# A change to a kernel

A Trainium2 kernel in raw Bass. Each change is traced through the code before it is run; then its result is given, and at the end why.

## The inputs

From the reference program:

~~~python
kernel_name = 'mk_macaron_d1_jaxref_r8_b5c540'
~~~

The reference program's inputs, by name, type and shape:

~~~text
L0_attn_hidden_states: float32 [2, 1024, 128]
L0_attn_in_proj_w: float32 [128, 512]
L0_attn_conv_w: float32 [256, 4]
L0_attn_conv_b: float32 [256]
L0_attn_x_proj_w: float32 [256, 96]
L0_attn_dt_proj_w: float32 [64, 256]
L0_attn_dt_bias: float32 [256]
L0_attn_A_log: float32 [256, 16]
L0_attn_D_param: float32 [256]
L0_attn_out_proj_w: float32 [256, 128]
L0_ffn_Wg: float32 [128, 8]
L0_ffn_bg: float32 [8]
L0_ffn_W1: float32 [8, 128, 512]
L0_ffn_b1: float32 [8, 512]
L0_ffn_W2: float32 [8, 512, 128]
L0_ffn_b2: float32 [8, 128]
L0_ffn_gamma: float32 [128]
L0_ffn_beta: float32 [128]
~~~

## The kernel

This version passes the check below. Parts that the changes do not touch are left out, as marked.

~~~python
from contextlib import ExitStack
import concourse.bass as bass
from concourse import mybir
F32 = mybir.dt.float32
F32R = mybir.dt.float32r
ALU = mybir.AluOpType
ACT = mybir.ActivationFunctionType
AX = mybir.AxisListType.X
P = 128
CT = 256
TT = CT // P
LAG = 4
# ... lines 13 to 17 left out
SPREAD = 2
BB = 3
HALF_LN2 = 0.34657359027997264
LEAD = 0.28174657258139
A1, A0 = 1.267423698171514, 1.1272198435930603
B1, B0 = -0.7712079220645582, 2.0020421682902847
def wait(eng, sem, value):
    if isinstance(value, int) and value <= 0:
        return
    eng.wait_ge(sem, value)
def macaron(nc, hidden, in_w, conv_w, conv_b, xp_w, dt_w, dt_b, a_log, d_par, out_w,
            Wg, bg, W1, b1, W2, b2, gamma, beta, cw_dram, out):
    NB, L, D = hidden.shape
    E, _, DFF = W1.shape
    M = DFF // P
    DI = in_w.shape[1] // 2
    H = DI // P
    NS = a_log.shape[1]
    KC = conv_w.shape[1]
# ... lines 37 to 44 left out
    ROWS = NB1 + 3 * H
    with ExitStack() as ctx:
        def sb(name, shape, dt=F32):
            return ctx.enter_context(nc.sbuf_tensor(name, shape, dt))
        def sem(name):
            return ctx.enter_context(nc.semaphore(name))
        def flat(ap):
            return ap.rearrange("p a b -> p (a b)")
        w1_hi = sb("w1_hi", [P, E, DFF], F32R)
        w1_lo = sb("w1_lo", [P, E, DFF], F32R)
        w2 = sb("w2", [P, E, M, D])
        wg_hi = sb("wg_hi", [P, E], F32R)
        wg_lo = sb("wg_lo", [P, E], F32R)
        win_hi = sb("win_hi", [P, 2 * DI], F32R)
        win_lo = sb("win_lo", [P, 2 * DI], F32R)
        xp_sb = sb("xp_sb", [P, H, R + 2 * NS])
        dtw_sb = sb("dtw_sb", [R, DI])
        wout_sb = sb("wout_sb", [P, H, D])
# ... lines 63 to 66 left out
        cols = sb("cols", [P, ROWS])
        convw_sb = sb("convw_sb", [P, H, KC])
        a_neg = sb("a_neg", [P, H, NS])
        ident = sb("ident", [P, P])
        pick = sb("pick", [2 * 2 * NS, 2 * NS], F32R)
        mhalf = sb("mhalf", [P, 2 * TT])
        rank = sb("rank", [P, 2 * TT, E])
        b1_col = cols[:, 0:NB1]
        convb_col = cols[:, NB1:NB1 + H]
        dtb_col = cols[:, NB1 + H:NB1 + 2 * H]
# ... lines 77 to 83 stand in the diff
        x_hi = sb("x_hi", [P, 2 * CT], F32R)
        x_lo = sb("x_lo", [P, 2 * CT], F32R)
        gated = sb("gated", [P, 2, 2 * CT])
        acc = sb("acc", [P, 2 * CT])
        on = xn
# ... lines 89 to 110 left out
        sp_bias = sb("sp_bias", [P, 3])
# ... lines 112 to 118 left out
        xpad = sb("xpad", [P, H, KC - 1 + CT])
        halo = sb("halo", [P, 2, H, KC - 1])
        u = sb("u", [P, H, CT])
        zs_next = sb("zs_next", [P, H, CT])
        z_tanh, x_tanh = gated[:, 0], gated[:, 1]
        zs = sb("zs", [P, H, CT])
        dt_low = flat(xm[:, :, :])[0:R]
        bc = sb("bc", [4 * NS, CT], F32R)
        dt = sb("dt", [P, H, CT])
        dtu = sb("dtu", [P, H, CT])
        decay = sb("decay", [P, NSLOT, H, CT])
        drive = sb("drive", [P, 2, H, CT])
        state = sb("state", [P, 2, H, CT])
        seen = sb("seen", [P, 2, H, CT])
# ... lines 133 to 145 stand in the diff
        ld_vec = sem("ld_vec")
        ld_mamba = sem("ld_mamba")
        consts_made = sem("consts_made")
        ident_made = sem("ident_made")
        pool_setup = sem("pool_setup")
# ... lines 151 to 157 stand in the diff
        x_turned = sem("x_turned")
        x_split = sem("x_split")
        logits_made = sem("logits_made")
        route = sem("route")
        tanhs = sem("tanhs")
# ... lines 163 to 170 left out
        out_turned = sem("out_turned")
# ... lines 172 to 192 left out
        dt_read = sem("dt_read")
        sp_act = sem("sp_act")
        sp_dve = sem("sp_dve")
        begun = sem("begun")
        bc_spread = sem("bc_spread")
        decay_made = sem("decay_made")
        drive_made = sem("drive_made")
        scanned = sem("scanned")
        seen_made = sem("seen_made")
        y_added = sem("y_added")
        carry_kept = sem("carry_kept")
        carry_moved = sem("carry_moved")
# ... lines 205 to 213 stand in the diff
        SPD = 6
        SPA = 5
        def parts(k):
            if not isinstance(k, int):
                return True, True
# ... lines 219 to 222 left out
        def chunk_ok(c):
            return not isinstance(c, int) or 0 <= c < CHUNKS
        def unit_ok(k):
            return not isinstance(k, int) or 0 <= k < UNITS
        def x_tile(k, j):
            at = TT * k + j if j < TT else TT * (k - LAG) + j - TT
            return xs[:, at, :] if isinstance(at, int) else xs[:, bass.ds(at, 1), :].rearrange("p a d -> p (a d)")
        def x_chunk(c):
            at = TT * c
            return xs[:, at:at + TT, :] if isinstance(at, int) else xs[:, bass.ds(at, TT), :]
# ... lines 233 to 238 left out
                body(k)
        def bc_wide(n, half):
            return bc_bank[n % BB][:, half * CT:(half + 1) * CT].rearrange(
                "p (a t) -> p a t", a=1).to_broadcast([P, H, CT])
# ... lines 243 to 262 stand in the diff
            def gates(k):
                t0, t1 = span(k)
                c0, c1 = t0 * P, t1 * P
                wait(sp, cwT_made, k + 1)
                sp.dma_start(cw_dram[:, c0:c1], cwT[:, c0:c1]).then_inc(cw_stored, 16)
                wait(sp, gate_done, E * k)
                sp.wait_ge(cw_stored, 16 * k + 16)
                for i in range(E // SPREAD):
                    e0, e1 = SPREAD * i, SPREAD * i + SPREAD
                    src = cw_dram[e0:e1, c0:c1].rearrange("(a e) c -> a e c", a=1).to_broadcast([P, SPREAD, c1 - c0])
                    sp.dma_start(cwB[:, e0:e1, c0:c1], src).then_inc(cw_spread[i], 16)
            def store(q, b):
                rows_out = out[b].rearrange("(q p) d -> p q d", p=P)
                if isinstance(q, int):
                    c = NB * q + b
                    dst, src = rows_out[:, TT * q:TT * q + TT, :], xs[:, TT * c:TT * c + TT, :]
                else:
                    to = sp.snap(TT * q)
                    at = sp.snap(TT * NB * q + TT * b)
                    dst, src = rows_out[:, bass.ds(to, TT), :], xs[:, bass.ds(at, TT), :]
                sp.wait_ge(ffn2_added, NB * q + b + 1)
                sp.dma_start(dst, src).then_inc(stored, 16)
            for k in range(LAG + 1):
                gates(k)
            with sp.Fori(0, (CHUNKS - LAG - 1) // NB) as q:
                for b in range(NB):
                    gates(NB * q + LAG + 1 + b)
                    store(q, b)
            for c in range((CHUNKS - LAG - 1) // NB * NB, CHUNKS):
                if c + LAG + 1 < UNITS:
                    gates(c + LAG + 1)
                store(c // NB, c % NB)
            sp.wait_ge(stored, 16 * CHUNKS)
        @block.gpsimd
        def _(pool):
# ... lines 298 to 300 left out
            g.affine_select(out=ident[:, :], in_=ident[:, :], compare_op=ALU.not_equal, fill=1.0, base=0,
                            pattern=[[-1, P]], channel_multiplier=1).then_inc(ident_made, 1)
            g.memset(mhalf[:, :], -0.5)
            for i, value in enumerate((HALF_LN2, A1, B1)):
                g.memset(sp_bias[:, i:i + 1], value)
# ... lines 306 to 312 left out
            def add_state(c, n):
                pool.wait_ge(seen_made, NS * c + n + 1)
                if n == 0:
                    wait(pool, carry_moved, 2 * c)
                    pool.wait_ge(begun, 2 * c + 1)
                else:
                    pool.wait_ge(y_added, NS * c + n)
                g.tensor_tensor(flat(y_acc[:, :, :]), flat(y_acc[:, :, :]), flat(seen[:, n % 2]),
                                ALU.add).then_inc(y_added, 1)
                g.tensor_copy(carry_new[:, :, n:n + 1], state[:, n % 2, :, CT - 1:CT]).then_inc(carry_kept, 1)
            def add_expert(k, e):
                t0, t1 = span(k)
                c0, c1 = t0 * P, t1 * P
# ... lines 326 to 331 stand in the diff
                    g.tensor_tensor(acc[:, c0:c1], acc[:, c0:c1], gated[:, e % 2, c0:c1], ALU.add).then_inc(acc_added, 1)
            def out_affine(k):
                t0, t1 = span(k)
                pool.wait_ge(ln_o, 4 * k + 4)
# ... lines 336 to 339 left out
                g.tensor_tensor(on[:, t0:t1], on[:, t0:t1], gb, ALU.mult).then_inc(affine, 1)
                pool.wait_ge(affine, 2 * k + 1)
                g.tensor_tensor(on[:, t0:t1], on[:, t0:t1], bb, ALU.add).then_inc(affine, 1)
            def k_is0(k):
                return isinstance(k, int) and k == 0
# ... lines 345 to 351 stand in the diff
                    if e == 3 and unit_ok(k - 1):
                        out_affine(k - 1)
                for e in range(E):
# ... lines 355 to 360 stand in the diff
                        for n in N_OF[e]:
                            if n >= 1:
                                add_state(c2, n - 1)
                    if e == 3 and unit_ok(k + 1):
# ... lines 365 to 368 left out
        def _(dve):
# ... lines 370 to 374 left out
            def split(hi, lo, src):
                v.tensor_copy(hi, src).then_inc(split_made, 1)
                n_split[0] += 1
                dve.wait_ge(split_made, n_split[0])
                v.tensor_tensor(lo, src, hi.bitcast(F32), ALU.subtract).then_inc(split_made, 1)
                n_split[0] += 1
            def carry_wait():
                v.memset(spare[:, :], 0.0)
            def ln_stats(src, tiles, st, done, count):
                carry_wait()
                for j in tiles:
                    last = v.bn_stats(st[:, j, :], src(j))
# ... lines 387 to 389 left out
            def ln_moments(tiles, st, mv, ve, done, count):
# ... lines 391 to 395 left out
                v.tensor_scalar(ve[:, t0:t1], mv[:, t0:t1, 1:2].rearrange("p a b -> p (a b)"), EPS_LN, None,
                                ALU.add).then_inc(done, 1)
            def ln_apply(src, dst, tiles, mv, rs, done):
                for j in tiles:
                    last = v.tensor_scalar(dst[:, j, :], src(j), mv[:, j, 0:1], rs[:, j:j + 1],
                                           ALU.subtract, ALU.mult)
                last.then_inc(done, 1)
# ... lines 403 to 408 stand in the diff
                ln_stats(lambda j: x_tile(k, j), tiles, f_st, ln_f, 4 * k)
                ln_moments(tiles, f_st, f_mv, f_ve, ln_f, 4 * k)
            def pre_apply(k):
                tiles = range(*span(k))
                dve.wait_ge(rstd_f, k + 1)
                wait(dve, x_turned, k)
                ln_apply(lambda j: x_tile(k, j), xn, tiles, f_mv, f_rs, ln_f)
            def pre_split(k):
                t0, t1 = span(k)
                c0, c1 = t0 * P, t1 * P
                dve.wait_ge(x_turned, k + 1)
                wait(dve, work_full, WORK * (k - 1) + E * M)
                if isinstance(k, int) and k == 0:
                    v.tensor_copy(x_hi[:, c0:c1], f_bank[:, c0:c1]).then_inc(x_split, 1)
                dve.wait_ge(x_split, 2 * k + 1)
                v.tensor_tensor(x_lo[:, c0:c1], f_bank[:, c0:c1], x_hi[:, c0:c1].bitcast(F32),
                                ALU.subtract).then_inc(x_split, 1)
            def router(k, i):
# ... lines 427 to 431 left out
                if i == 0:
                    dve.wait_ge(logits_made, k + 1)
                    bgw = bg_sb[:, :].rearrange("p (a e) -> p a e", a=1).to_broadcast([P, nt, E])
                    made = v.tensor_tensor(lg[:, cut], f_bank[:, t0 * E:t1 * E].rearrange("p (a e) -> p a e", e=E),
                                           bgw, ALU.add)
# ... lines 437 to 441 left out
                elif i == 2:
                    wait(dve, tanhs, k)
# ... lines 444 to 483 left out
                else:
                    wait(dve, cw_turned, k)
                    made = v.tensor_tensor(cw[:, cut], num[:, cut], wide(den), ALU.mult)
                made.then_inc(route, 1)
            def cw_copy(k):
# ... lines 489 to 491 left out
                wait(dve, cw_stored, 16 * k)
                wait(dve, out_turned, k)
                v.tensor_copy(cwT[:, c0:c1], f_bank[0:E, c0:c1]).then_inc(cwT_made, 1)
            def gate(k, e):
                t0, t1 = span(k)
                c0, c1 = t0 * P, t1 * P
                dve.wait_ge(work_full, WORK * k + E * M + e + 1)
                if e % SPREAD == 0:
                    dve.wait_ge(cw_spread[e // SPREAD], 16 * k + 16)
                wait(dve, acc_added, ADDS * k + (max(1, e - 2) if e >= 2 else 0))
                v.tensor_tensor(gated[:, e % 2, c0:c1], work[e % WB][:, c0:c1], cwB[:, e, c0:c1],
                                ALU.mult).then_inc(gate_done, 1)
            def out_norm(k):
                tiles = range(*span(k))
                dve.wait_ge(out_turned, k + 1)
# ... lines 507 to 512 left out
            def out_add(k):
                f1, f2 = parts(k)
                dve.wait_ge(affine, 2 * k + 2)
                if f1:
                    v.tensor_tensor(x_chunk(k), x_chunk(k), on[:, 0:TT], ALU.add).then_inc(ffn1_added, 1)
                if f2:
                    v.tensor_tensor(x_chunk(k - LAG), x_chunk(k - LAG), on[:, TT:2 * TT], ALU.add).then_inc(ffn2_added, 1)
# ... lines 520 to 525 left out
            def m_apply(c):
                dve.wait_ge(rstd_m, c + 1)
                wait(dve, dt_made, c)
                ln_apply(m_tile(c), xm, range(TT), m_mv, m_rs, ln_m)
            def m_split(c):
                dve.wait_ge(xm_turned, c + 1)
                wait(dve, inz_made, c)
                dve.wait_ge(xm_split, 2 * c + 1)
                v.tensor_tensor(xm_lo[:, :], m_bank[:, 0:CT], xm_hi[:, :].bitcast(F32), ALU.subtract).then_inc(xm_split, 1)
            def m_halo(c):
                dve.wait_ge(xpad_made, c + 1)
                v.tensor_copy(xpad[:, :, 0:KC - 1], halo[:, 0]).then_inc(halo_set, 1)
# ... lines 538 to 540 left out
                v.tensor_copy(halo[:, 1], xpad[:, :, CT:CT + KC - 1]).then_inc(halo_set, 1)
            def m_carry(c):
                dve.wait_ge(carry_kept, NS * c + NS)
                v.tensor_copy(carry[:, 0], carry[:, 1]).then_inc(carry_moved, 1)
                dve.wait_ge(carry_moved, 2 * c + 1)
                v.tensor_copy(carry[:, 1], carry_new[:, :, :]).then_inc(carry_moved, 1)
            def m_conv(c, routes=()):
                for t in range(KC - 1):
                    for step in routes[2 * t:2 * t + 1]:
                        router(*step)
                    dve.wait_ge(conv, KC * c + t + 1)
                    for h in range(H):
                        last = v.scalar_tensor_tensor(u[:, h], xpad[:, h, t:t + CT], convw_sb[:, h, t:t + 1],
                                                      u[:, h], ALU.mult, ALU.add)
                        if h == 0:
                            for step in routes[2 * t + 1:2 * t + 2]:
                                router(*step)
                    last.then_inc(conv, 1)
            def m_silu(c, of_z):
                if of_z:
                    dve.wait_ge(z_read, 2 * c + 2)
                else:
                    dve.wait_ge(x_tanhed, c + 1)
                a = flat((zs_next if of_z else u)[:, :, :])
                v.scalar_tensor_tensor(a, z_tanh if of_z else x_tanh, 1.0, a, ALU.add, ALU.mult).then_inc(silu, 1)
            def m_xdbl(c):
# ... lines 567 to 588 stand in the diff
                    dve.wait_ge(bc_spread, NS * c + n + 1)
                    if n == 0:
                        dve.wait_ge(sp_dve, SPD * c + SPD)
                    if n >= 2:
                        dve.wait_ge(scanned, NS * c + n - 1)
                    v.tensor_tensor(drive[:, n % 2], dtu[:, :, :], bc_wide(n, 0), ALU.mult).then_inc(drive_made, 1)
                for step in routes[0:1]:
                    router(*step)
                if n >= 1:
                    dve.wait_ge(scanned, NS * c + n)
                    wait(dve, y_added, NS * c + n - 2)
                    v.tensor_tensor(seen[:, (n - 1) % 2], state[:, (n - 1) % 2], bc_wide(n - 1, 1),
                                    ALU.mult).then_inc(seen_made, 1)
                for step in routes[1:2]:
                    router(*step)
                if n < NS:
                    dve.wait_ge(drive_made, NS * c + n + 1)
                    dve.wait_ge(decay_made, NS * c + n + 1)
                    wait(dve, carry_kept, NS * c + n - 1)
                    if n >= 2:
                        dve.wait_ge(seen_made, NS * c + n - 1)
                    if n == 0:
                        wait(dve, carry_moved, 2 * c)
                    for h in range(H):
                        last = v.tensor_tensor_scan(state[:, n % 2, h], decay[:, n % NSLOT, h], drive[:, n % 2, h],
                                                    carry[:, 0, h, n:n + 1], ALU.mult, ALU.add)
                        if h == 0:
                            for step in routes[2:3]:
                                router(*step)
                    last.then_inc(scanned, 1)
                for step in routes[3:]:
                    router(*step)
            def m_gate(c):
                dve.wait_ge(y_added, NS * c + NS)
                dve.wait_ge(begun, 2 * c + 2)
                v.tensor_tensor(flat(y_acc[:, :, :]), flat(y_acc[:, :, :]), flat(zs[:, :, :]), ALU.mult).then_inc(y_gated, 1)
            def m_add(c):
                dve.wait_ge(mamba_made, c + 1)
# ... lines 627 to 650 stand in the diff
            v.tensor_scalar(gamma_h[:, :], gamma_h[:, :], 0.5, None, ALU.mult).then_inc(scaled, 1)
            v.tensor_scalar(beta_h[:, :], beta_h[:, :], 0.5, None, ALU.mult).then_inc(scaled, 1)
# ... lines 653 to 660 stand in the diff
                c1, c2, c3 = k - 1, k - 2, k - 3
                for e in range(E):
                    routes = [(k, i) for i in ROUTES[e]] if unit_ok(k) and not (isinstance(k, int) and k == 0) else []
                    state_routes, other_routes = routes[:4], routes[4:]
                    if e == 5 and unit_ok(k):
                        cw_copy(k)
# ... lines 667 to 675 stand in the diff
                            router(*step)
                    if e == 0 and chunk_ok(c2):
                        m_halo(c2)
                        m_conv(c2, other_routes)
                    else:
                        if e == 2 and chunk_ok(c2):
                            m_silu(c2, True)
                        for step in other_routes:
                            router(*step)
                    if e == 1 and unit_ok(k - 1):
                        out_norm(k - 1)
                    if e == 2 and unit_ok(k - 1):
                        out_apply(k - 1)
# ... lines 689 to 706 stand in the diff
                        m_split(c1)
                    if unit_ok(k + 1):
                        if e == 3:
                            pre_norm(k + 1)
                        if e == 4:
                            pre_apply(k + 1)
                        if e == 6:
                            pre_split(k + 1)
                    if chunk_ok(c2):
                        for n in N_OF[e]:
                            m_state(c2, n)
            over_units(dve, body)
        @block.scalar
        def _(act):
            s = nc.scalar
            act.dma_start(gamma_h[:, :], gamma.rearrange("(a e) -> a e", a=1).to_broadcast([P, D])).then_inc(ld_mamba, 16)
            act.dma_start(beta_h[:, :], beta.rearrange("(a e) -> a e", a=1).to_broadcast([P, D])).then_inc(ld_mamba, 16)
# ... lines 724 to 740 stand in the diff
            def softmax_tanh(k):
                t0, t1 = span(k)
                act.wait_ge(route, ROUTE * k + 3)
                s.activation(ex[:, t0:t1], sh[:, t0:t1], ACT.Tanh, scale=0.5).then_inc(tanhs, 1)
            def m_xin(c):
# ... lines 746 to 754 stand in the diff
                last.then_inc(conv, 1)
            def m_zin(c):
                act.wait_ge(inz_made, c + 1)
                wait(act, begun, 2 * c)
                s.activation(flat(zs_next[:, :, :]), m_bank[:, :], ACT.Copy, scale=0.5).then_inc(z_read, 1)
                wait(act, acc_added, ADDS * (c + 2))
                s.activation(z_tanh, m_bank[:, :], ACT.Tanh, scale=0.5).then_inc(z_read, 1)
            def m_xtanh(c):
                act.wait_ge(conv, KC * c + KC)
                s.activation(x_tanh, flat(u[:, :, :]), ACT.Tanh).then_inc(x_tanhed, 1)
            def m_xdbl(c):
                act.wait_ge(xdbl_made, c + 1)
                s.activation(dt_low, m_bank[0:R, 0:CT], ACT.Copy).then_inc(xdbl_read, 1)
                wait(act, bc_spread, NS * c)
                s.activation(bc[0:2 * NS, :], m_bank[R:R + 2 * NS, 0:CT], ACT.Copy).then_inc(xdbl_read, 1)
            def m_pre(c):
# ... lines 771 to 784 stand in the diff
                f1, f2 = parts(c + 1)
                if f2:
# ... lines 787 to 799 stand in the diff
                    last = s.activation(y_acc[:, h], u[:, h], ACT.Copy, scale=dpar_col[:, h:h + 1])
                last.then_inc(begun, 1)
                s.activation(flat(zs[:, :, :]), flat(zs_next[:, :, :]), ACT.Copy).then_inc(begun, 1)
            def x_high(k):
# ... lines 804 to 806 left out
                wait(act, work_full, WORK * (k - 1) + E * M)
                s.activation(x_hi[:, c0:c1], f_bank[:, c0:c1], ACT.Copy).then_inc(x_split, 1)
            def m_high(c):
                act.wait_ge(xm_turned, c + 1)
# ... lines 811 to 816 stand in the diff
                for h in range(H):
# ... lines 818 to 841 stand in the diff
                    for n in range(2, N_HIGH):
                        decays(c2, n)
                if chunk_ok(c1):
                    m_high(c1)
                if chunk_ok(c2):
                    for n in range(N_HIGH, N_X):
                        decays(c2, n)
                if unit_ok(k + 1):
                    x_high(k + 1)
                if chunk_ok(c2):
                    for n in range(N_X, N_XIN):
                        decays(c2, n)
# ... lines 854 to 860 stand in the diff
        def _(pe):
            t = nc.tensor
            def three(dst, hi_w, lo_w, hi_x, lo_x):
                t.matmul(dst, hi_w, hi_x, start=True, stop=False)
                t.matmul(dst, hi_w, lo_x, start=False, stop=False)
                return t.matmul(dst, lo_w, hi_x, start=False, stop=True)
            def last_use(uses, i):
                return max(j for j in range(uses) if j % WB == i)
            def turn_x(k):
                pe.wait_ge(ln_f, 4 * k + 4)
                wait(pe, cwT_made, k)
                for j in range(*span(k)):
                    last = t.transpose(f_bank[:, j * P:(j + 1) * P], xn[:, j, :], ident[:, :])
                last.then_inc(x_turned, 1)
            def logits(k):
                pe.wait_ge(x_split, 2 * k + 2)
                for j in range(*span(k)):
                    xh, xl = x_hi[:, j * P:(j + 1) * P], x_lo[:, j * P:(j + 1) * P]
                    dst = f_bank[:, j * E:(j + 1) * E]
                    t.matmul(dst, xh, wg_hi[:, :], start=True, stop=False)
                    t.matmul(dst, xh, wg_lo[:, :], start=False, stop=False)
                    last = t.matmul(dst, xl, wg_hi[:, :], start=False, stop=True)
                last.then_inc(logits_made, 1)
            def turn_cw(k):
                pe.wait_ge(route, ROUTE * k + ROUTE)
                wait(pe, ln_o, 4 * k)
# ... lines 887 to 889 left out
            def w1(k, e, m):
# ... lines 891 to 895 left out
                if i < WB:
                    wait(pe, gate_done, E * (k - 1) + last_use(E, i) + 1)
                else:
                    pe.wait_ge(gelu_done, E * M * k + i - WB + 1)
# ... lines 900 to 902 left out
            def w2_(k, e):
                t0, t1 = span(k)
                c0, c1 = t0 * P, t1 * P
                if e < WB:
                    pe.wait_ge(gelu_done, E * M * k + last_use(E * M, e) + 1)
                else:
                    pe.wait_ge(gate_done, E * k + e - WB + 1)
                if isinstance(k, int) and k == 0 and e == 0:
                    pe.wait_ge(ld_w2, 16 * (E + 1))
# ... lines 912 to 915 left out
            def turn_out(k):
# ... lines 917 to 919 left out
                for j in range(*span(k)):
                    dst = f_bank[:, j * D:(j + 1) * D]
                    t.matmul(dst, acc[:, j * P:(j + 1) * P], ident[:, :], start=True, stop=False)
                    last = t.matmul(dst, cwT[:, j * P:(j + 1) * P], b2_sb[:, :], start=False, stop=True)
                last.then_inc(out_turned, 1)
            def turn_xm(c):
                pe.wait_ge(ln_m, 4 * c + 4)
                wait(pe, mamba_added, c - 1)
# ... lines 928 to 930 left out
            def in_proj(c, z, done):
                pe.wait_ge(xm_split, 2 * c + 2)
                if z:
                    pe.wait_ge(conv, KC * c + 1)
# ... lines 935 to 945 left out
            def dt_proj(c):
                pe.wait_ge(xdbl_read, 3 * c + 3)
                for h in range(H):
                    last = t.matmul(m_bank[:, h * CT:(h + 1) * CT], dtw_sb[:, h * P:(h + 1) * P], dt_low,
                                    start=True, stop=True)
                last.then_inc(dt_made, 1)
            def spread(c, n):
                pe.wait_ge(xdbl_read, 3 * c + 3)
                wait(pe, seen_made, NS * c + max(n - BB + 1, 0))
                bank = bc_bank[n % BB]
                for i, row in enumerate((n, NS + n)):
                    one = pick[:, row:row + 1].to_broadcast([4 * NS, P])
                    last = t.matmul(bank[:, i * CT:(i + 1) * CT], one, bc[:, :], start=True, stop=True)
                last.then_inc(bc_spread, 1)
            def out_proj(c):
                pe.wait_ge(y_gated, c + 1)
                if chunk_ok(c + 1):
                    pe.wait_ge(dt_read, 2 * (c + 1) + 2)
                for j in range(TT):
                    for h in range(H):
                        last = t.matmul(m_bank[:, j * D:(j + 1) * D], y_acc[:, h, j * P:(j + 1) * P], wout_sb[:, h, :],
                                        start=h == 0, stop=h == H - 1)
                last.then_inc(mamba_made, 1)
            pe.wait_ge(ident_made, 1)
            pe.wait_ge(ld_vec, 16 * 6)
            t.transpose(m_bank[:, 0:ROWS], rows, ident[0:ROWS, 0:ROWS]).then_inc(cols_turned, 1)
            turn_x(0)
            logits(0)
            def body(k):
                c1, c2, c3 = k - 1, k - 2, k - 3
                for e in range(E):
                    if e == 5 and unit_ok(k):
                        turn_cw(k)
                    if e == 0 and chunk_ok(c3):
                        spread(c3, N_A)
# ... lines 981 to 987 stand in the diff
                    if not chunk_ok(c2):
                        continue
                    if e == 0:
                        in_proj(c2, 1, inz_made)
                    if e == 5:
                        x_proj(c2)
                    if e == 7:
                        dt_proj(c2)
                for e in range(E):
                    if unit_ok(k):
                        w2_(k, e)
                    if e == 2 and chunk_ok(c3):
                        out_proj(c3)
                    if chunk_ok(c2):
                        if e == 1:
                            pe.wait_ge(cols_made, 2)
                        for n in N_OF[e]:
                            spread(c2, n)
                    if chunk_ok(c1):
# ... lines 1007 to 1010 left out
                    if e == 5 and unit_ok(k + 1):
                        turn_x(k + 1)
                    if e == 7 and unit_ok(k + 1):
# ... lines 1014 to 1034 left out
~~~

## The check

Each version is built for the chip and then run in the instruction-level simulator with its race detector on. The run must end, and the outputs must be finite and agree with the reference within bounds. A version can fail by a data race, a semaphore race, a deadlock, NaN or inf, wrong values, a read of memory that it has not written, or a refusal by the build. The simulator fills memory that was never written with NaN and refuses most reads of bytes that still belong to an earlier tile.

## Change 1, to the kernel above

~~~diff
--- before.py
+++ after.py
@@ -77,7 +77,10 @@
         dpar_col = cols[:, NB1 + 2 * H:ROWS]
         xs = sb("xs", [P, NT, D])
         hid = sb("hid", [P, E * M, 2 * CT])
-        rows = hid[0:ROWS, E + 2, 0:P]
+        STAGED = E * M - E - 3
+        w1_in = [hid[:, E * M - 1 - e, :] for e in range(E)]
+        wg_in, win_in = hid[:, STAGED + 2, 0:E], hid[:, STAGED + 1, 0:2 * DI]
+        rows = hid[0:ROWS, STAGED, 0:P]
         cwB = sb("cwB", [P, E, 2 * CT])
         cwT = sb("cwT", [E, 2 * CT])
         xn = sb("xn", [P, 2 * TT, D])
@@ -133,13 +136,16 @@
         y_acc = sb("y_acc", [P, H, CT])
         carry = sb("carry", [P, 2, H, NS])
         carry_new = sb("carry_new", [P, H, NS])
-        sp_abs, sp_exp = drive[:, 0], xn[:, :, :].rearrange("p (h r) d -> p h (r d)", h=H)
+        sp_abs = acc[:, :].rearrange("p (h t) -> p h t", h=H)
+        sp_exp = xn[:, :, :].rearrange("p (h r) d -> p h (r d)", h=H)
         sp_pos, sp_tanh, sp_b = dt[:, :, :], sp_abs, sp_abs
-        sp_s4, sp_sq, sp_a = sp_exp, drive[:, 1], drive[:, 1]
+        sp_s4, sp_sq = sp_exp, xpad[:, :, KC - 1:]
+        sp_a = sp_sq
         work = [ctx.enter_context(nc.psum_tensor(f"work{i}", [P, 512], F32)) for i in range(WB)]
         f_bank = ctx.enter_context(nc.psum_tensor("f_bank", [P, 512], F32))
         m_bank = ctx.enter_context(nc.psum_tensor("m_bank", [P, 512], F32))
         bc_bank = [ctx.enter_context(nc.psum_tensor(f"bc_bank{i}", [P, 512], F32)) for i in range(BB)]
+        ld_x0 = sem("ld_x0")
         ld_x = sem("ld_x")
         ld_w1 = [sem(f"ld_w1_{e}") for e in range(E)]
         ld_w2 = sem("ld_w2")
@@ -151,7 +157,7 @@
         split_made = sem("split_made")
         cols_turned = sem("cols_turned")
         cols_made = sem("cols_made")
-        a_exp = sem("a_exp")
+        a_made = sem("a_made")
         scaled = sem("scaled")
         ln_f = sem("ln_f")
         rstd_f = sem("rstd_f")
@@ -205,9 +211,9 @@
         y_gated = sem("y_gated")
         mamba_made = sem("mamba_made")
         mamba_added = sem("mamba_added")
-        N_OF = {0: [], 1: [], 2: [0], 3: [1, 2], 4: [3, 4], 5: [5, 6], 6: [7], 7: [8]}
-        N_A = 9
-        N_HIGH, N_X, N_XIN = 11, 13, 14
+        N_OF = {0: [], 1: [], 2: [0], 3: [1], 4: [2, 3], 5: [4], 6: [5, 6], 7: [7]}
+        N_A = 8
+        N_HIGH, N_X, N_XIN = 10, 13, 14
         ROUTE = 23
         ROUTES = {0: range(10), 1: range(10, 14), 2: range(14, 19), 3: range(19, ROUTE)}
         ROUTES.update({e: () for e in range(4, E)})
@@ -243,20 +249,25 @@
         block = ctx.enter_context(nc.Block())
         @block.sync
         def _(sp):
-            for b in range(NB):
-                for r in range(TT):
-                    dst = xs[:, :, :].rearrange("p (q b r) d -> p q b r d", b=NB, r=TT)[:, :, b, r]
-                    src = hidden[b].rearrange("(q r p) d -> p q r d", p=P, r=TT)[:, :, r]
-                    sp.dma_start(dst, src).then_inc(ld_x, 16)
+            def load_x(b, r, q0):
+                dst = xs[:, :, :].rearrange("p (q b r) d -> p q b r d", b=NB, r=TT)[:, q0:, b, r]
+                src = hidden[b].rearrange("(q r p) d -> p q r d", p=P, r=TT)[:, q0:, r]
+                sp.dma_start(dst, src).then_inc(ld_x, 16)
+            sp.dma_start(xs[:, 0:TT, :], hidden[0, 0:CT].rearrange("(r p) d -> p r d", p=P)).then_inc(ld_x0, 16)
             sp.dma_start(rows[0:NB1, :], b1.rearrange("e (m p) -> (e m) p", p=P)).then_inc(ld_vec, 16)
             for i, v in enumerate((conv_b, dt_b, d_par)):
                 sp.dma_start(rows[NB1 + H * i:NB1 + H * i + H, :],
                              v.rearrange("(h p) -> h p", p=P)).then_inc(ld_vec, 16)
             sp.dma_start(bg_sb[:, :], bg.rearrange("(a e) -> a e", a=1).to_broadcast([P, E])).then_inc(ld_vec, 16)
-            sp.dma_start(hid[:, E, 0:E], Wg).then_inc(ld_vec, 16)
+            sp.dma_start(wg_in, Wg).then_inc(ld_vec, 16)
             for e in range(E):
-                sp.dma_start(hid[:, e, :], W1[e]).then_inc(ld_w1[e], 16)
-            sp.dma_start(hid[:, E + 1, 0:2 * DI], in_w).then_inc(ld_mamba, 16)
+                sp.dma_start(w1_in[e], W1[e]).then_inc(ld_w1[e], 16)
+            sp.dma_start(win_in, in_w).then_inc(ld_mamba, 16)
+            for e in range(E):
+                sp.dma_start(w2[:, e], W2[e].rearrange("(m p) d -> p m d", p=P)).then_inc(ld_w2, 16)
+            for b in range(NB):
+                for r in range(TT):
+                    load_x(b, r, 1 if b == 0 else 0)
             sp.dma_start(xp_sb[:, :, :], xp_w.rearrange("(h p) n -> p h n", p=P)).then_inc(ld_mamba, 16)
             sp.dma_start(dtw_sb[:, :], dt_w).then_inc(ld_mamba, 16)
             sp.dma_start(wout_sb[:, :, :], out_w.rearrange("(h p) n -> p h n", p=P)).then_inc(ld_mamba, 16)
@@ -326,6 +337,8 @@
                 pool.wait_ge(gate_done, E * k + e + 1)
                 if e == 1:
                     wait(pool, out_turned, k)
+                    if chunk_ok(k - 2):
+                        pool.wait_ge(sp_dve, SPD * (k - 2) + SPD)
                     g.tensor_tensor(acc[:, c0:c1], gated[:, 0, c0:c1], gated[:, 1, c0:c1], ALU.add).then_inc(acc_added, 1)
                 else:
                     pool.wait_ge(acc_added, ADDS * k + e - 1)
@@ -345,7 +358,7 @@
             def body(k):
                 c1, c2, c3 = k - 1, k - 2, k - 3
                 for e in range(E):
-                    if chunk_ok(c3):
+                    if chunk_ok(c3) and e < E - 1:
                         add_state(c3, N_A + e - 1)
                     if e == 1 and unit_ok(k - 1):
                         rstd_unit(k - 1, o_ve, o_rs, ln_o, rstd_o)
@@ -355,6 +368,9 @@
                     if e == 0 and chunk_ok(c1):
                         pool.wait_ge(ln_m, 4 * c1 + 3)
                         g.tensor_tensor(m_rs[:, :], m_ve[:, :], mhalf[:, 0:TT], ALU.pow).then_inc(rstd_m, 1)
+                    if e == 0 and chunk_ok(c3):
+                        add_state(c3, NS - 2)
+                        add_state(c3, NS - 1)
                     if e >= 1 and unit_ok(k):
                         add_expert(k, e)
                     if chunk_ok(c2):
@@ -403,6 +419,8 @@
             def pre_norm(k):
                 tiles = range(*span(k))
                 if isinstance(k, int) and k == 0:
+                    dve.wait_ge(ld_x0, 16)
+                if isinstance(k, int) and k == 1:
                     dve.wait_ge(ld_x, 16 * NB * TT)
                 if parts(k)[1]:
                     wait(dve, mamba_added, k - LAG + 1)
@@ -567,22 +585,22 @@
                 dve.wait_ge(xdbl_read, 3 * c + 2)
                 v.tensor_tensor(bc[2 * NS:4 * NS, :], m_bank[R:R + 2 * NS, 0:CT],
                                 bc[0:2 * NS, :].bitcast(F32), ALU.subtract).then_inc(xdbl_read, 1)
+            def m_s4(c):
+                dve.wait_ge(sp_act, SPA * c + 2)
+                v.scalar_tensor_tensor(sp_s4, sp_tanh, 1.0, sp_exp, ALU.add, ALU.mult).then_inc(sp_dve, 1)
             def m_softplus(c):
-                base = [SPD * c]
+                base = [SPD * c + 1]
                 def step(ins):
                     ins.then_inc(sp_dve, 1)
                     base[0] = base[0] + 1
                     dve.wait_ge(sp_dve, base[0])
-                dve.wait_ge(sp_act, SPA * c + 2)
-                step(v.scalar_tensor_tensor(flat(sp_s4), flat(sp_tanh), 1.0, flat(sp_exp), ALU.add, ALU.mult))
                 dve.wait_ge(sp_act, SPA * c + 4)
-                step(v.tensor_scalar(flat(sp_b), flat(sp_b), LEAD / 4, B0 * LEAD / 4, ALU.mult, ALU.add))
+                step(v.tensor_scalar(sp_b, sp_b, LEAD / 4, B0 * LEAD / 4, ALU.mult, ALU.add))
                 dve.wait_ge(sp_act, SPA * c + 5)
-                step(v.scalar_tensor_tensor(flat(sp_b), flat(sp_a), A0, flat(sp_b), ALU.add, ALU.mult))
-                step(v.tensor_tensor(flat(sp_b), flat(sp_b), flat(sp_s4), ALU.mult))
+                step(v.scalar_tensor_tensor(sp_b, sp_a, A0, sp_b, ALU.add, ALU.mult))
+                step(v.tensor_tensor(sp_b, sp_b, sp_s4, ALU.mult))
                 dve.wait_ge(dt_read, 2 * c + 2)
-                wait(dve, decay_made, NS * c)
-                step(v.tensor_tensor(flat(dt[:, :, :]), flat(sp_b), flat(sp_pos), ALU.add))
+                step(v.tensor_tensor(dt[:, :, :], sp_b, sp_pos, ALU.add))
                 v.tensor_tensor(flat(dtu[:, :, :]), flat(dt[:, :, :]), flat(u[:, :, :]), ALU.mult).then_inc(sp_dve, 1)
             def m_state(c, n, routes=()):
                 if n < NS:
@@ -627,24 +645,23 @@
                 v.tensor_tensor(x_chunk(c), x_chunk(c), m_bank[:, 0:TT * D].rearrange("p (a d) -> p a d", d=D),
                                 ALU.add).then_inc(mamba_added, 1)
             dve.wait_ge(ld_vec, 16 * 6)
-            split(wg_hi[:, :], wg_lo[:, :], hid[:, E, 0:E])
+            split(wg_hi[:, :], wg_lo[:, :], wg_in)
             pre_norm(0)
             dve.wait_ge(consts_made, 1)
             dve.wait_ge(pool_setup, 2)
             pre_apply(0)
-            for e in range(2):
-                dve.wait_ge(ld_w1[e], 16)
-                split(w1_hi[:, e], w1_lo[:, e], hid[:, e, :])
-            pre_split(0)
-            for i in range(14):
-                router(0, i)
-            for e in range(2, E):
-                dve.wait_ge(ld_w1[e], 16)
-                split(w1_hi[:, e], w1_lo[:, e], hid[:, e, :])
-            dve.wait_ge(ld_mamba, 16 * 8)
-            split(win_hi[:, :], win_lo[:, :], hid[:, E + 1, 0:2 * DI])
             dve.wait_ge(cols_turned, 1)
             v.tensor_copy(cols[:, :], m_bank[:, 0:ROWS]).then_inc(cols_made, 1)
+            for e in range(E):
+                if e == 1:
+                    pre_split(0)
+                if e == 3:
+                    for i in range(14):
+                        router(0, i)
+                dve.wait_ge(ld_w1[e], 16)
+                split(w1_hi[:, e], w1_lo[:, e], w1_in[e])
+            dve.wait_ge(ld_mamba, 16 * 8)
+            split(win_hi[:, :], win_lo[:, :], win_in)
             dve.wait_ge(cols_made, 1)
             v.tensor_scalar(convb_col, convb_col, 0.5, None, ALU.mult)
             v.tensor_scalar(flat(convw_sb[:, :, :]), flat(convw_sb[:, :, :]), 0.5, None, ALU.mult)
@@ -653,8 +670,6 @@
             dve.wait_ge(ident_made, 1)
             v.tensor_copy(pick[0:2 * NS, :], ident[0:2 * NS, 0:2 * NS])
             v.tensor_copy(pick[2 * NS:4 * NS, :], ident[2 * NS:4 * NS, 2 * NS:4 * NS]).then_inc(cols_made, 1)
-            dve.wait_ge(a_exp, 1)
-            v.tensor_scalar(flat(a_neg[:, :, :]), flat(a_neg[:, :, :]), -1.0, None, ALU.mult).then_inc(cols_made, 1)
             for i in range(14, ROUTE):
                 router(0, i)
             def body(k):
@@ -667,9 +682,9 @@
                     if chunk_ok(c2):
                         if e == 4:
                             m_silu(c2, False)
-                        if e == 6:
+                        if e == 7:
                             m_xdbl(c2)
-                    if chunk_ok(c3):
+                    if chunk_ok(c3) and e < E - 1:
                         m_state(c3, N_A + e, state_routes)
                     else:
                         for step in state_routes:
@@ -689,18 +704,24 @@
                     if e == 4 and unit_ok(k - 1):
                         out_add(k - 1)
                 for e in range(E):
+                    if e == 2 and chunk_ok(c3):
+                        m_gate(c3)
                     if unit_ok(k):
                         gate(k, e)
-                    if e == 0 and chunk_ok(c3):
-                        m_gate(c3)
                     if e == 0 and chunk_ok(c1):
                         m_norm(c1)
+                    if e == 0 and chunk_ok(c3):
+                        m_state(c3, NS - 1)
                     if e == 0 and chunk_ok(c2):
+                        m_s4(c2)
+                    if e == 0 and chunk_ok(c3):
+                        m_state(c3, NS)
+                    if e == 1 and chunk_ok(c2):
                         m_softplus(c2)
-                    if e == 2:
-                        if chunk_ok(c3):
-                            m_add(c3)
-                            m_carry(c3)
+                    if e == 2 and chunk_ok(c3):
+                        m_carry(c3)
+                    if e == 3 and chunk_ok(c3):
+                        m_add(c3)
                     if e == 1 and chunk_ok(c1):
                         m_apply(c1)
                     if e == 4 and chunk_ok(c1):
@@ -724,17 +745,13 @@
             act.dma_start(a_neg[:, :, :], a_log.rearrange("(h p) n -> p h n", p=P)).then_inc(ld_mamba, 16)
             act.dma_start(convw_sb[:, :, :], conv_w.rearrange("(h p) n -> p h n", p=P)).then_inc(ld_mamba, 16)
             act.dma_start(b2_sb[:, :], b2).then_inc(ld_w2, 16)
-            for e in range(E):
-                act.dma_start(w2[:, e], W2[e].rearrange("(m p) d -> p m d", p=P)).then_inc(ld_w2, 16)
-            act.wait_ge(ld_mamba, 16 * 8)
-            s.activation(flat(a_neg[:, :, :]), flat(a_neg[:, :, :]), ACT.Exp).then_inc(a_exp, 1)
             act.wait_ge(cols_made, 1)
             def gelu(k, e, m):
                 t0, t1 = span(k)
                 c0, c1 = t0 * P, t1 * P
                 i = e * M + m
                 act.wait_ge(work_full, WORK * k + i + 1)
-                if isinstance(k, int) and k == 0 and i == 0:
+                if isinstance(k, int) and k == 0 and i == STAGED:
                     act.wait_ge(split_made, 2 * (E + 2))
                 s.activation(hid[:, i, c0:c1], work[i % WB][:, c0:c1], ACT.Gelu,
                              bias=b1_col[:, i:i + 1]).then_inc(gelu_done, 1)
@@ -746,9 +763,9 @@
                 act.wait_ge(inx_made, c + 1)
                 wait(act, conv, KC * c)
                 wait(act, halo_set, 3 * c)
+                wait(act, sp_dve, SPD * c)
                 s.activation(xpad[:, :, KC - 1:], m_bank[:, :].rearrange("p (h t) -> p h t", h=H),
                              ACT.Copy).then_inc(xpad_made, 1)
-                wait(act, sp_dve, SPD * c)
                 for h in range(H):
                     last = s.activation(u[:, h], m_bank[:, h * CT:(h + 1) * CT], ACT.Identity,
                                         scale=convw_sb[:, h, KC - 1:KC], bias=convb_col[:, h:h + 1])
@@ -771,14 +788,10 @@
                 act.wait_ge(dt_made, c + 1)
                 if isinstance(c, int) and c == 0:
                     act.wait_ge(pool_setup, 2)
-                wait(act, scanned, NS * c - 1)
+                act.wait_ge(out_turned, c + 2)
                 for h in range(H):
                     src = m_bank[:, h * CT:(h + 1) * CT]
                     last = s.activation(sp_abs[:, h], src, ACT.Abs, bias=dtb_col[:, h:h + 1])
-                last.then_inc(dt_read, 1)
-                for h in range(H):
-                    src = m_bank[:, h * CT:(h + 1) * CT]
-                    last = s.activation(sp_pos[:, h], src, ACT.Relu, bias=dtb_col[:, h:h + 1])
                 last.then_inc(dt_read, 1)
             def m_softplus(c):
                 act.wait_ge(dt_read, 2 * c + 1)
@@ -787,13 +800,18 @@
                     act.wait_ge(ffn2_added, c + 2 - LAG)
                 else:
                     act.wait_ge(ffn1_added, c + 2)
-                s.activation(flat(sp_exp), flat(sp_abs), ACT.Exp, scale=-1.0).then_inc(sp_act, 1)
-                s.activation(flat(sp_tanh), flat(sp_abs), ACT.Tanh, scale=0.5, bias=sp_bias[:, 0:1]).then_inc(sp_act, 1)
+                s.activation(sp_exp, sp_abs, ACT.Exp, scale=-1.0).then_inc(sp_act, 1)
+                s.activation(sp_tanh, sp_abs, ACT.Tanh, scale=0.5, bias=sp_bias[:, 0:1]).then_inc(sp_act, 1)
+            def m_squares(c):
                 act.wait_ge(sp_dve, SPD * c + 1)
-                s.activation(flat(sp_sq), flat(sp_s4), ACT.Square, scale=0.25).then_inc(sp_act, 1)
+                s.activation(sp_sq, sp_s4, ACT.Square, scale=0.25).then_inc(sp_act, 1)
                 act.wait_ge(sp_act, SPA * c + 3)
-                s.activation(flat(sp_b), flat(sp_sq), ACT.Square, bias=sp_bias[:, 2:3]).then_inc(sp_act, 1)
-                s.activation(flat(sp_a), flat(sp_sq), ACT.Square, bias=sp_bias[:, 1:2]).then_inc(sp_act, 1)
+                s.activation(sp_b, sp_sq, ACT.Square, bias=sp_bias[:, 2:3]).then_inc(sp_act, 1)
+                s.activation(sp_a, sp_sq, ACT.Square, bias=sp_bias[:, 1:2]).then_inc(sp_act, 1)
+                for h in range(H):
+                    src = m_bank[:, h * CT:(h + 1) * CT]
+                    last = s.activation(sp_pos[:, h], src, ACT.Relu, bias=dtb_col[:, h:h + 1])
+                last.then_inc(dt_read, 1)
             def m_begin(c):
                 wait(act, mamba_made, c)
                 for h in range(H):
@@ -811,6 +829,8 @@
                 wait(act, inz_made, c)
                 s.activation(xm_hi[:, :], m_bank[:, 0:CT], ACT.Copy).then_inc(xm_split, 1)
             def decays(c, n):
+                if isinstance(c, int) and c == 0 and n == 0:
+                    act.wait_ge(a_made, 2)
                 if n == 0:
                     act.wait_ge(sp_dve, SPD * c + SPD - 1)
                 wait(act, scanned, NS * c + n - NSLOT + 1)
@@ -818,24 +838,33 @@
                     last = s.activation(decay[:, n % NSLOT, h], dt[:, h], ACT.Exp, scale=a_neg[:, h, n:n + 1])
                 last.then_inc(decay_made, 1)
             def body(k):
-                c1, c2 = k - 1, k - 2
+                c1, c2, c3 = k - 1, k - 2, k - 3
                 for e in range(E):
-                    if unit_ok(k):
-                        for m in range(M):
+                    for m in range(M):
+                        if unit_ok(k):
                             gelu(k, e, m)
+                        if e == E - 1 and m == 1 and chunk_ok(c2):
+                            m_xdbl(c2)
                     if e == 0 and unit_ok(k):
                         softmax_tanh(k)
                     if chunk_ok(c2):
                         if e == 1:
                             m_zin(c2)
-                        if e == 6:
-                            m_xdbl(c2)
                         if e == 3:
                             m_xtanh(c2)
                         if e == 7:
                             m_pre(c2)
+                if isinstance(k, int) and k == 0:
+                    act.wait_ge(ld_mamba, 16 * 8)
+                    s.activation(flat(a_neg[:, :, :]), flat(a_neg[:, :, :]), ACT.Exp).then_inc(a_made, 1)
+                    act.wait_ge(a_made, 1)
+                    s.activation(flat(a_neg[:, :, :]), flat(a_neg[:, :, :]), ACT.Copy, scale=-1.0).then_inc(a_made, 1)
                 if chunk_ok(c2):
                     m_softplus(c2)
+                if chunk_ok(c3):
+                    decays(c3, NS - 1)
+                if chunk_ok(c2):
+                    m_squares(c2)
                     for n in range(2):
                         decays(c2, n)
                     m_begin(c2)
@@ -854,7 +883,7 @@
                 if chunk_ok(c1):
                     m_xin(c1)
                 if chunk_ok(c2):
-                    for n in range(N_XIN, NS):
+                    for n in range(N_XIN, NS - 1):
                         decays(c2, n)
             over_units(act, body)
         @block.tensor
@@ -981,7 +1010,7 @@
                     for m in range(M):
                         if unit_ok(k):
                             w1(k, e, m)
-                        if m == 0 and e >= 1 and chunk_ok(c3) and N_A + e < NS:
+                        if m == 0 and e >= 1 and chunk_ok(c3):
                             spread(c3, N_A + e)
                     if e == 1 and unit_ok(k - 1):
                         turn_out(k - 1)
~~~

### Trace

1. The hunks, in order:
   - Staging: `rows`, `w1_in`, `wg_in`, `win_in` move to the top slots of `hid`.
   - Aliases: `sp_abs/tanh/b` leave `drive[:,0]` for `acc`; `sp_sq/sp_a` leave `drive[:,1]` for `xpad`'s body.
   - `ld_x0` is new and `a_exp` becomes `a_made`.
   - `N_OF`, `N_A`, `N_HIGH` change.
   - SP loads are reordered, W2 moving to SP.
   - Pool: a new `sp_dve` wait in `add_expert`; states 14 and 15 are added in the second loop.
   - DVE: `pre_norm` waits, `m_s4` split out, setup order, `m_xdbl` at e=7, and moves of `m_gate`, `m_add`, `m_carry` and the last states.
   - Act: `a_neg` made in body 0, gelu guard at `STAGED`, `m_xin` wait order, `m_pre` without Relu, `m_squares`, `decays(c3, NS-1)`.
   - PE: the spread condition is dropped.

2. Sizes. The old `N_A + e` with e=7 gave NS, so NS=16 and E=8. `hid[:, e, :]` of 512 columns takes `W1[e]`, so DFF=512 and M=4. STAGED=32-8-3=21: W1 sits in slots 31..24, Wg in 23, `in_w` in 22, rows in 21. Gelus 0..20 touch none of these. Gelu 21 waits `split_made` 2*(8+2)=20: Wg, eight W1, in_w are ten splits of two. The order Wg, W1[0..7], in_w is unchanged, so per-expert counts hold. Rows are read by PE before `cols_made` 1, which Act waits for. Closed.

3. Loads. `ld_x` still gets NB*TT DMAs, with b=0 starting at q=1, and chunk 0 comes by `ld_x0`, `xs[:, 0:TT]`, rows `(r p)`, the same layout. `pre_norm(1)` waits for all. `ld_w2` still totals 9*16 and `ld_mamba` 8*16.

4. Setup cycle? The DVE copy of `cols` needs the PE transpose, which needs only `ident_made` and `ld_vec`; PE then does `turn_x(0)`, whose `ln_f` 4 comes from the earlier `pre_apply(0)`. `pre_split(0)` and `router(0, 0..13)` follow that. In the old order those routers also ran before Act could get past `cols_made`, so none needs a tanh. `a_neg` gets Exp, a wait on `a_made` 1, then Copy by -1; `decays(0,0)` waits 2. `cols_made` now stops at 2; the printed waiters ask 1 and 2.

5. State coverage. `N_OF` gives 0..7; the first loop e=0..6 gives `m_state` 8..14, the second loop e=0 gives 15 and 16. Spreads are 0..7, then 8 at e=0 and 9..15. Pool adds 0..6, then 7..13, then 14 and 15. Each occurs once.

6. Can spread 15 stall? It waits `seen_made` 16c+13, from `m_state(13)` at DVE e=5. Act's `m_xdbl(c2)`, after gelu(7,1), waits for all 16 spreads of c3, and PE issues spread 15 between w1(7,0) and w1(7,1). DVE's `m_xdbl` at e=7 and PE's `dt_proj` come after. No cycle.

7. Decay slots. The wait `scanned NS*c+n-NSLOT+1` matches slot reuse across chunks only if NSLOT divides 16. Old `decays(15)` at the body's end needed 16-NSLOT scans while DVE had nine before router 2's tanh wait, so NSLOT is at least 7, hence at least 8. With 8: `m_high` follows decays(9), needing scanned 2, which e=3 supplies before `m_split` at e=4. `x_high` follows decays(12), needing 5; DVE has 0..4 by e=5, just before `pre_split` at e=6. decays(13) and (14) need 6 and 7, done by e=6. Exact, and closed.

8. Last decay. Act runs `m_softplus(c2)`, then `decays(c3,15)`, then `m_squares(c2)`. DVE runs `m_state(c3,15)`, then `m_s4(c2)`, then `m_state(c3,16)`. The scan needs the first two Act parts; `m_squares` needs `sp_dve` 6c+1 from `m_s4`. No loop. The scan also wants `carry_kept` 14, from add_state(13) at Pool e=6.

9. Does Relu or the sum overwrite `dt` too early, now that the `decay_made` wait is gone? Relu follows `m_squares`' wait for `sp_dve` 6c+1 on Act; DVE posts that from `m_s4`, after `m_state(c3,15)` has waited for `decay_made` of `decays(c3,15)`, so Act's old reads of `dt` are known to be done. DVE's sum waits `dt_read` 2c+2, posted by Relu. The old `dtu` read finished before `m_s4`. Counts: `m_s4` 1, four steps, `dtu`: six, so SPD and SPD-1 are right.

10. `acc` as scratch. `m_pre(c2)` waits `out_turned` c+2=k, so `turn_out(k-1)` has read `acc`. `add_expert(k,1)`, the next writer, waits SPD*(k-2)+SPD. DVE reaches that in `m_softplus` after gate(k,1), which needs only earlier units' `acc_added`; gate(k,2) comes later. Pool has states 14 and 15 before it, fed at DVE e=0. No cycle.

11. `xpad` as scratch. `m_halo` and all taps precede `conv` KC*c+KC, which Act waits in `m_xtanh`, and `m_squares` also waits on DVE's later `m_s4`. The next writer, `m_xin(c1)`, has `wait(act, sp_dve, SPD * c)` moved ahead of the `xpad` write, so DVE's read of `sp_a` is done. `halo` already saved the tail. The 3-D views are [P,2,256] throughout.

12. `m_bank`. Relu now reads it late, but `out_proj(c3)` waits `dt_read` 2(c+1)+2, posted by Relu. So no PE write meets the Act read, the bank collision the Trainium skill warns of. `m_add(c3)` follows `mamba_made`, and precedes `pre_norm(k+1)`, which wants `mamba_added` k-2=c3+1, in the same e=3.

13. `m_add` moved from e=2 to e=3, behind gate(k,3), which needs `w2_(k,3)`. `turn_xm(c1)` on PE waits `mamba_added`; its e is in the left-out lines. At e=3 or 4 it follows `w2_(k,3)` and closes; at e=2 it would lock. The printed lines do not show the latter; `m_split` at e=4 fits the former.

14. `m_gate` at e=2 waits y_added 16, from Pool e=0, then `out_proj` at PE e=2; `m_begin(c2)` on Act waits `mamba_made` after decays(1). Pool's add_state(c2,0) wants `begun` and `carry_moved`, from DVE e=2. In order.

15. Weighing: no fault found. The riskiest new access is the softplus scratch in `acc`, closed by the `out_turned` wait in `m_pre` and `pool.wait_ge(sp_dve, SPD * (k - 2) + SPD)`. The residue is a deadlock through the unseen place of `turn_xm`. The forecast is a pass.

Verdict before the run: it passes the check (chance of passing: 77 in 100).

### Result

The version passed the check.

## Why change 1 passed

A near version deadlocked:

~~~text
DeadlockException: Deadlock detected!
simulate(): machine quiescent with 12 timeline(s) still parked — deadlock:
  Core 0: DVE waits for ACT, ACT waits for DVE.
  The program has branches, so an instruction said to be still to come may never run.
  Core 0: DVE is stuck at I-1578 (TensorTensor, kernel.py:552): xm_split (Sem149) is 2 and must be >= 3. ACT I-4753 (Activation, kernel.py:830) would add 1, but comes 3 instructions after I-4749, where ACT is stuck; 11 more instructions would add to it.
[cut]
~~~

From that version to this one:

~~~diff
--- before.py
+++ after.py
@@ -214,5 +214,5 @@
         N_OF = {0: [], 1: [], 2: [0], 3: [1], 4: [2, 3], 5: [4], 6: [5, 6], 7: [7]}
         N_A = 8
-        N_HIGH, N_X, N_XIN = 11, 13, 14
+        N_HIGH, N_X, N_XIN = 10, 13, 14
         ROUTE = 23
         ROUTES = {0: range(10), 1: range(10, 14), 2: range(14, 19), 3: range(19, ROUTE)}
~~~

The tightest place is Act's run of decays ahead of `m_high(c1)`. `decays` opens with `wait(act, scanned, NS * c + n - NSLOT + 1)`. DVE reaches `m_split(c1)` at e=4, before that trip's `for n in N_OF[e]`, so only states 0 and 1 (e=2 and e=3) are scanned by then. `m_split` waits for `xm_split` 2c+1, which `m_high` supplies.

`NSLOT` is in a left-out line; 8 fits both runs. With `N_HIGH` 10, the last decay before `m_high` is n=9, which needs two scans of its chunk: exactly met. With the near version's 11, n=10 needs three. The third is `m_state(c2, 2)`, behind `m_split` in DVE order.

The message shows that circle: DVE is stuck with `xm_split` at 2, needing 3, which is `m_split(1)`. Act's I-4753 would add it but comes after the stuck I-4749, likely the first activation of `decays(0, 10)`. The rule is the code's own waits together with in-order queues, which the Trainium skill states for ScalarE and VectorE. The change made `N_OF` later by moving state 2 to e=4, and lowered `N_HIGH` to 10 to match. The cut at `N_X` is equally exact: n=12 needs five scans, and e=5 ends with five before `pre_split` at e=6.

On a chip. No chip run of this version is shown, and a pass in the simulator leaves that open.

The trace in hindsight. The forecast was right. Step 7 decided it: it matched decays(9) against the two scans that exist before `m_split`, the place where the near version locks.

One part of step 7 is false: "DVE had nine before router 2's tanh wait, so NSLOT is at least 7". That wait is `wait(dve, tanhs, k)`, met by unit k-1's tanh, which Act issues before the late decays of the same body; it does not stop DVE there. The bound of 7 does not follow, although the value 8 fits both runs.

Step 13 rested on left-out lines for `turn_xm`; the pass settles that doubt, as no deadlock occurred. `NSLOT` itself is also unprinted.

To carry over. When a change shifts which step scans which state, recount, at each handoff between the two in-order queues, how many scans precede the blocking wait against what the last decay issued before the handoff needs.
